# A change to a kernel

A Trainium2 kernel in raw Bass. Each change is traced through the code before it is run; then its result is given, and at the end why.

## The kernel

This version passes the check below. Parts that the changes do not touch are left out, as marked.

~~~python
from contextlib import ExitStack
import concourse.bass as bass
from concourse import mybir
ALU = mybir.AluOpType
ACT = mybir.ActivationFunctionType
F32 = mybir.dt.float32
F32R = mybir.dt.float32r
BF16 = mybir.dt.bfloat16
I32 = mybir.dt.int32
AX = mybir.AxisListType
P = 128
EPS = 1e-5
BIG = 1000000.0
ROUND = 12582912.0
def passed(eng, sem):
    eng.sem_inc(sem)
def split_dma(eng, out, in_, parts, sem):
    even = parts // 16 * 16
    eng.dma_start(out[0:even], in_[0:even]).then_inc(sem, 16)
    eng.dma_start(out[even:parts], in_[even:parts]).then_inc(sem, 16)
def over_tiles(eng, step, n):
    step(0, 0, 0, False)
# ... lines 23 to 27 left out
def gps_layer(nc, x, src, dst, gnn_w, attn_l, attn_r, wq, wkv, wproj, bproj,
              gate_w, gate_b, w1, b1, w2, b2, out):
    N, D = x.shape
    H, DH = attn_l.shape
    E, _, F = w1.shape
    QH = 8
    QD = D // QH
    KC = D // P
    T, J = 125, 4
    TS = T * J
    NS = N // TS
    assert NS * TS == N and NS % 2 == 1
    CAP = -(-5 * N // (4 * E))
    T3 = 124
    TS3 = T3 * J
    ST = -(-CAP // TS3)
    ROWS = ST * TS3
    NF = F // P
    HW = DH + E
    TW = H * HW + H
    XW = TW + H + E
    MW = D + E
    GW = D + 2
    table = nc.dram_tensor("graph_table", [N, TW], F32, kind="Internal").ap()
    table_l = nc.dram_tensor("alpha_l_table", [N, H], F32, kind="Internal").ap()
    NB = E * ROWS // T3
    base = ExitStack()
    def sb_in(stack, name, shape, dt=F32):
        return stack.enter_context(nc.sbuf_tensor(name, shape, dt))
    def ps_in(stack, name, shape):
        return stack.enter_context(nc.psum_tensor(name, shape, F32))
    def sem_in(stack, name):
        return stack.enter_context(nc.semaphore(name))
    def tok(t, s, w):
        return t[bass.ds(s * TS, TS), :].rearrange("(p j) w -> p j w", j=J)
    def wide(a, n):
        dims = list(a.shape)
# ... lines 65 to 67 left out
    with base:
# ... lines 69 to 78 left out
        row_at = sb("row_at", [T3, NB], I32)
# ... lines 80 to 93 left out
        ones_b = sb("ones_b", [T, T], BF16)
        base_b = sb("base_b", [1, J * E], BF16)
        prob = sb("prob", [T3, NB])
        s_pool_passed = sem_in(base, "s_pool_passed")
        s_dve_passed = sem_in(base, "s_dve_passed")
        s_act_passed = sem_in(base, "s_act_passed")
        late = ExitStack()
        q_all = sb_in(late, "q_all", [P, KC, N])
        with ExitStack() as ph, nc.Block() as block:
            def sb1(name, shape, dt=F32):
                return sb_in(ph, name, shape, dt)
            wqkvp = q_all[:, 0, N - 4 * KC * D:N].rearrange("p (n c i) -> p n c i", n=4, c=KC)
            attn_bc = q_all[:, 1, N - 2 * D:N].rearrange("p (n i) -> p n i", n=2)
# ... lines 107 to 147 left out
            s_w_in = sem_in(ph, "s_w_in")
# ... lines 149 to 187 left out
            def _(sp):
                def load_x(s, par):
                    split_dma(sp, x_sb[:, par, :, 0:D], tok(x, s, D), T, x_in[par])
                load_x(0, 0)
                for n, w in enumerate((wq, wkv[0:D, :], wkv[D:2 * D, :], wproj)):
                    sp.dma_start(wqkvp[:, n, :, :], w.rearrange("(c p) i -> p c i", p=P)).then_inc(s_w_in, 16)
                sp.dma_start(wg_raw, gnn_w.rearrange("(c p) o -> p c o", p=P)).then_inc(s_w_in, 16)
                sp.dma_start(gate_in, gate_w.rearrange("(c p) e -> p c e", p=P)).then_inc(s_w_in, 16)
                for n, a in enumerate((attn_r, attn_l)):
                    sp.dma_start(attn_bc[:, n, :], a.rearrange("(a h) d -> a (h d)", a=1).partition_broadcast(P))\
                      .then_inc(s_w_in, 16)
                load_x(1, 1)
                for n, idx in enumerate((src, dst)):
                    sp.dma_start(idx_all[:, :, n, :], idx[0:N].rearrange("(s p j) -> p s j", p=T, j=J))\
                      .then_inc(s_later_in, 16)
                sp.dma_start(gate_bc[:, :], gate_b.rearrange("(a e) -> a e", a=1).partition_broadcast(T))\
                  .then_inc(s_later_in, 16)
                sp.dma_start(b_row[:, :], bproj.rearrange("(a n) -> a n", a=1)).then_inc(s_later_in, 16)
                for par in range(2):
                    for j in range(J):
                        sp.dma_start(x_sb[T:T + 1, par, j, 0:D], bproj.rearrange("(a n) -> a n", a=1)).then_inc(s_later_in, 16)
                def step(s, par, h, last, load):
                    if load:
                        sp.wait_ge(s_xn_ready, s + 1)
                        load_x(s + 2, par)
                    sp.wait_ge(s_tab_ready, J * (s + 1))
                    split_dma(sp, tok(table, s, TW), tab_sb[:, par, :, 0:TW], T, tab_out[par])
                    sp.dma_start(tok(table_l, s, H), tab_sb[:, par, :, TW:TW + H]).then_inc(tab_out[par], 16)
                step(0, 0, 0, False, True)
                step(1, 1, 0, False, True)
                with sp.Fori(1, (NS - 3) // 2) as i:
                    step(2 * i, 0, i, False, True)
                    step(2 * i + 1, 1, i, False, True)
                step(NS - 3, 0, (NS - 3) // 2, False, True)
                step(NS - 2, 1, 0, False, False)
                step(NS - 1, 0, 0, True, False)
                sp.wait_ge(tab_out[0], 48 * (NS // 2 + 1))
                sp.wait_ge(tab_out[1], 48 * (NS // 2))
                sp.wait_ge(s_later_in, 16 * (4 + 2 * J))
# ... lines 227 to 289 left out
            def _(act):
                def xn_high(s, par):
                    act.wait_ge(s_xn_ready, s + 1)
                    act.activation(xn_hi[:, par, :, 0:D], xn[:, :, :], ACT.Copy).then_inc(s_xnhi_ready, 1)
                act.wait_ge(s_const1, 1)
                xn_high(0, 0)
                for n, o in enumerate((wq_hi, wk_hi, wv_t, wp_t)):
                    act.wait_ge(s_w_t, n + 1)
                    act.activation(o[:, :, 0:D], psR[n][:, :].rearrange("p (c o) -> p c o", c=KC), ACT.Copy)\
                       .then_inc(s_wsplit, 1)
                act.wait_ge(s_prep_mm, 1)
                act.activation(wg_t, psG[1][:, :].rearrange("p (c o) -> p c o", c=KC), ACT.Copy).then_inc(s_wgt, 1)
                act.wait_ge(s_wa, 4)
                act.wait_ge(s_prep, 6)
                act.activation(wx_hi[:, :, :], wx_f[:, :, :], ACT.Copy).then_inc(s_wsplit, 1)
                def step(s, par, h, last):
                    act.wait_ge(s_t_done, s + 1)
                    for c in range(KC):
                        act.activation(xt_hi[:, c, :], psT[c][:, 0:TS], ACT.Copy).then_inc(s_hit_done, 1)
                    for c in range(KC):
                        act.wait_ge(s_q_mm, KC * s + c + 1)
                        act.wait_ge(s_q_done, KC * s)
                        act.activation(eq[:, c, :], psR[c][:, 0:TS], ACT.Exp).then_inc(s_eq_exp, 1)
                    for n in range(2):
                        act.wait_ge(s_k_mm, 2 * s + n + 1)
                        act.wait_ge(s_k_done, 2 * s)
                        act.activation(ek[:, n, :, :], psR[2 + n][0:T, :].rearrange("p (j o) -> p j o", j=2),
                                       ACT.Exp).then_inc(s_ek_exp, 1)
                    for n in range(2):
                        act.wait_ge(s_k_done, 2 * s + n + 1)
                        act.wait_ge(s_g_done, s)
                        act.activation(k_hi[:, 2 * n:2 * n + 2, :], kf[:, n, :, :], ACT.Copy).then_inc(s_khi_done, 1)
                    if not last:
                        act.wait_ge(s_g_done, s)
                        xn_high(s + 1, 1 - par)
                    for j in range(J):
                        act.wait_ge(s_xt_mm, J * s + j + 1)
                        if j == 0:
                            act.wait_ge(tab_out[par], 48 * h)
                            if not (isinstance(s, int) and s < 2):
                                act.wait_ge(s_xl_done, s - 1)
                        act.activation(tab_sb[:, par, j, :], psR[j][0:T, 0:XW], ACT.Copy).then_inc(s_tab_ready, 1)
                over_tiles(act, step, NS)
# ... lines 333 to 549 left out
        with ExitStack() as ph, nc.Block() as block:
            def sb2(name, shape, dt=F32):
                return sb_in(ph, name, shape, dt)
            HJ = J * QH
# ... lines 554 to 622 left out
            s_q_cur = sem_in(ph, "s_q_cur")
# ... lines 624 to 629 left out
            s_qp_done = sem_in(ph, "s_qp_done")
# ... lines 631 to 651 left out
            NATT, NPR, NLG, NROUTE, NPLACE, NAWAY = 7, 3, 3, 11, 4, 9
            def over_steps(eng, step):
                step(0, 0, 0, 2)
                step(1, 1, 0, 2)
                with eng.Fori(1, (NS - 3) // 2) as i:
                    step(2 * i, 0, i, 2)
                    step(2 * i + 1, 1, i, 2)
                step(NS - 3, 0, (NS - 3) // 2, 2)
                step(NS - 2, 1, (NS - 3) // 2, 1)
                step(NS - 1, 0, NS // 2, 0)
            @block.sync
            def _(sp):
                def load(s, par):
                    split_dma(sp, x_sb[:, par, :, 0:D], tok(x, s, D), T, x_in[par])
                load(0, 0)
                load(1, 1)
                def step(s, par, h, ahead):
                    sp.wait_ge(s_x2_ready, 2 * (s + 1))
                    split_dma(sp, tok(out, s, D), xd[:, par, :, :], T, x_out[par])
                    if ahead == 2:
                        sp.wait_ge(s_mix_mm, 2 * (s + 1))
                        load(s + 2, par)
                over_steps(sp, step)
                for par in range(2):
                    sp.wait_ge(x_out[par], 32 * (NS // 2 + (1 - par)))
            @block.gpsimd
            def _(pool):
                def idx_of(s, par, n):
                    pool.wait_ge(gat[par], 32 * J * n)
                    nc.gpsimd.tensor_copy(idx[:, par, :, :], idx_all[:, bass.ds(s, 1), :, :].rearrange("p a n j -> p (a n) j"))\
                      .then_inc(s_idx, 1)
                def gather(s, par):
                    pool.wait_ge(s_idx, s + 1)
                    passed(pool, s_pool_passed)
                    for n, (to, of) in enumerate(((gl, table_l), (gx, table))):
                        for j in range(J):
                            pool.indirect_dma_start(out=to[:, par, j, :], out_offset=None, in_=of,
                                                    in_offset=bass.IndirectOffsetOnAxis(ap=idx[:, par, n, j:j + 1], axis=0))\
                                .then_inc(gat[par], 16)
                def xl_of(s, par):
                    pool.wait_ge(s_mix_mm, 2 * (s - 1))
                    nc.gpsimd.tensor_copy(x_sb[0:T, par, :, D:MW],
                                          xl_all[:, bass.ds(s, 1), :, :].rearrange("p a j e -> p (a j) e")).then_inc(s_xl, 1)
                def token_of(s):
                    pool.wait_ge(s_at_ready, 3 * J * s)
                    passed(pool, s_pool_passed)
                    nc.gpsimd.tensor_scalar(tokn[:, :], tokn[:, :], float(TS), None, ALU.add).then_inc(s_token, 1)
                    nc.gpsimd.tensor_scalar(ntokn[:, :], ntokn[:, :], float(TS), None, ALU.subtract).then_inc(s_token, 1)
                idx_of(0, 0, 0)
                idx_of(1, 1, 0)
                gather(0, 0)
                gather(1, 1)
                idx_of(2, 0, 1)
                pool.wait_ge(s_bg_done, 2)
                for s in range(2):
                    nc.gpsimd.tensor_copy(x_sb[0:T, s, :, D:MW], xl_all[:, s, :, :]).then_inc(s_xl, 1)
                def step(s, par, h, ahead):
                    if ahead == 2:
                        pool.wait_ge(s_pr, NPR * s + 1)
                        gather(s + 2, par)
                        if not (isinstance(s, int) and s + 3 >= NS):
                            idx_of(s + 3, 1 - par, h + par + 1)
                        xl_of(s + 2, par)
                    token_of(s)
                over_steps(pool, step)
            @block.scalar
            def _(act):
                for c in range(KC):
                    act.wait_ge(s_gt_mm, KC)
                    act.activation(gt_sb[:, c, :], psB[c][:, 0:D], ACT.Copy).then_inc(s_gt_sb_done, 1)
                def inverse_t(s):
                    act.wait_ge(s_inv_mm, s + 1)
                    act.wait_ge(s_b_mm, KC * s)
                    act.activation(inv_t[:, :], inv_at, ACT.Copy).then_inc(s_inv_t, 1)
                def q_copy(s):
                    act.wait_ge(s_d_mm, s)
                    act.activation(q_cur[:, :, :], q_all[:, :, bass.ds(s * TS, TS)], ACT.Copy).then_inc(s_q_cur, 1)
                q_copy(0)
                q_copy(1)
                inverse_t(0)
                for c in range(KC):
                    act.wait_ge(s_mixw_mm, KC)
                    act.activation(mix_w[:, c, :], psM[:, KC + c, 0:MW], ACT.Copy).then_inc(s_mixw_set, 1)
                def att_exp(s):
                    act.wait_ge(s_att, NATT * s + 4)
                    act.activation(att2[:, :, :], att2[:, :, :], ACT.Exp).then_inc(s_att_exp, 1)
                def root(s):
                    act.wait_ge(s_aggr2, J * (s + 1))
                    act.wait_ge(s_rstd2, s)
                    act.activation(std[:, :], mv[:, :, 1], ACT.Sqrt, bias=eps2[:, :]).then_inc(s_std2, 1)
                def logit_exp(s):
                    act.wait_ge(s_route, NROUTE * s + 3)
                    act.activation(lex[:, :, :], lex[:, :, :], ACT.Exp).then_inc(s_l_exp, 1)
                def one_hots(s):
                    act.wait_ge(s_place, NPLACE * (s + 1))
                    act.wait_ge(s_perm_mm, s)
                    act.wait_ge(s_at_ready, 3 * J * s)
                    act.activation(nprb[:, :], prb[:, :], ACT.Copy, scale=-1.0).then_inc(s_away, 1)
                    passed(act, s_act_passed)
                    for j in range(J):
                        act.activation(away[:, j, 0:T3], upto[:, 0:T3], ACT.Abs, bias=row[:, j:j + 1], scale=-1.0)\
                           .then_inc(s_away, 1)
                    for j in range(J):
                        act.activation(away[:, j, T3:T3 + NB], upto[:, T3:T3 + NB], ACT.Abs, bias=blk[:, j:j + 1],
                                       scale=-1.0).then_inc(s_away, 1)
                    act.wait_ge(s_away, NAWAY * (s + 1))
                    act.wait_ge(s_token, 2 * (s + 1))
                    passed(act, s_act_passed)
                    for j in range(J):
                        act.activation(at_row[:, j, :], away[:, j, 0:T3], ACT.Relu, bias=1.0, scale=-1.0)\
                           .then_inc(s_at_ready, 1)
                        for n, (v, nv) in enumerate(((tokn, ntokn), (prb, nprb))):
                            act.activation(at_block[:, j, n, :], away[:, j, T3:T3 + NB], ACT.Relu, bias=v[:, j:j + 1],
                                           scale=nv[:, j:j + 1]).then_inc(s_at_ready, 1)
                def step(s, par, h, ahead):
                    root(s)
                    if ahead > 0:
                        inverse_t(s + 1)
                    logit_exp(s)
                    if ahead > 0:
                        att_exp(s + 1)
                    if ahead > 1:
                        q_copy(s + 2)
                    one_hots(s)
                att_exp(0)
                over_steps(act, step)
            @block.vector
            def _(dve):
# ... lines 780 to 800 left out
                def q_scaled(s):
                    dve.wait_ge(s_mix_mm, 2 * s)
                    for c in range(KC):
                        dve.wait_ge(s_b_mm, KC * s + c + 1)
                        nc.vector.tensor_tensor(qp[:, c, :], psB[c][:, 0:TS], q_all[:, c, bass.ds(s * TS, TS)], ALU.mult)\
                          .then_inc(s_qp_done, 1)
                def att_scores(s, par, n):
                    dve.wait_ge(gat[par], 32 * J * n)
# ... lines 809 to 813 left out
                    dve.wait_ge(s_att, NATT * s + 2)
                    nc.vector.tensor_reduce(atm[:, :], att2[:, :, :], axis=AX.X, op=ALU.max).then_inc(s_att, 1)
                    dve.wait_ge(s_att, NATT * s + 3)
                    nc.vector.tensor_tensor(att2[:, :, :], att2[:, :, :], wide(atm[:, :], H), ALU.subtract)\
# ... lines 818 to 932 left out
            def _(pe):
# ... lines 934 to 975 left out
                def den_spread(s):
                    pe.wait_ge(s_inv_t, s + 1)
                    pe.wait_ge(s_qp_done, KC * s)
                    for c in range(KC):
                        for j in range(J):
# ... lines 981 to 991 left out
                def mix(s):
                    pe.wait_ge(s_qp_done, KC * (s + 1))
                    for j in range(J):
                        for kc in range(KC):
                            ins = nc.tensor.matmul(psM[0:T, j, 0:MW], qp[:, kc, j * T:(j + 1) * T], mix_w[:, kc, :],
                                                   start=False, stop=kc == KC - 1)
                        if j % 2:
                            ins.then_inc(s_mix_mm, 1)
                def positions(s, ahead):
                    pe.wait_ge(s_route, NROUTE * s + 7)
                    pe.wait_ge(s_inv_t, s + 2 if ahead > 0 else NS)
                    nc.tensor.matmul(pos_at, ones_b[0:1, :], base_b[0:1, :], start=True, stop=False)
                    for k in range(1, J):
# ... lines 1005 to 1011 left out
                def listed(s, last):
                    pe.wait_ge(s_at_ready, 3 * J * (s + 1))
                    for j in range(J):
                        ins = nc.tensor.matmul(psP[0:T3, 0:2 * NB], at_row[:, j, :],
                                               at_block[:, j, :, :].rearrange("p n b -> p (n b)"),
                                               start=isinstance(s, int) and s == 0 and j == 0, stop=last and j == J - 1)
                    ins.then_inc(s_perm_mm, 1)
                def step(s, par, h, ahead):
                    if not (isinstance(s, int) and s == 0):
                        listed(s - 1, False)
# ... lines 1022 to 1033 left out
                q_ksum(1)
                x_part(0, 0, 1)
                mix(0)
                pe.wait_ge(s_bg_done, 2)
                over_steps(pe, step)
                listed(NS - 1, True)
        late.close()
        late.close()
        with ExitStack() as ph, nc.Block() as block:
            def sb3(name, shape, dt=F32):
                return sb_in(ph, name, shape, dt)
            NG = E * ST
            wraw = sb3("wraw", [P, KC * F + NF * D])
            w1_raw = wraw[:, 0:KC * F].rearrange("p (c f) -> p c f", c=KC)
            w2_raw = wraw[:, KC * F:].rearrange("p (c d) -> p c d", c=NF)
            w1_hi = sb3("w1_hi", [P, KC, F], F32R)
            w1_lo = sb3("w1_lo", [P, KC, F], F32R)
            w2_hi = sb3("w2_hi", [P, NF, D], F32R)
            w2_lo = sb3("w2_lo", [P, NF, D], F32R)
            b1_rows = sb3("b1_rows", [E * NF, P])
            b1_sb = sb3("b1_sb", [P, E * NF])
            b2_bc = sb3("b2_bc", [T3, E, D])
            xr = sb3("xr", [T3, ST, J, D])
            st6 = sb3("st6c", [T3, J, 6])
            mv = sb3("mvc", [T3, J, 2])
            std = sb3("std", [T3, J])
            rstd = sb3("rstdc", [T3, J])
            nmr = sb3("nmrc", [T3, J])
            eps_c = sb3("eps_c", [P, 1])
            xn3 = sb3("xn3", [T3, J, D])
            xt_hi = sb3("xt3_hi", [P, 2, KC, TS3], F32R)
            xt_lo = sb3("xt3_lo", [P, 2, KC, TS3], F32R)
            hf = sb3("hf", [P, 4, TS3])
            h_hi = sb3("h_hi", [P, 4, TS3], F32R)
            h_lo = sb3("h_lo", [P, 4, TS3], F32R)
            yb = sb3("yb", [T3, J, D])
            ys = sb3("ys", [T3, J, D])
            top = sb3("top", [T3, J, D])
            bottom = sb3("bottom", [T3, J, D])
            yc = sb3("yc", [T3, J, D])
            fin = sb3("fin", [T3, J, D], I32)
            o_sb = sb3("o_sb", [T3, 2, J, D])
            from_i = sb3("from_i", [T3, ST, J], I32)
            to_i = sb3("to_i", [T3, 2, J], I32)
            psX = [ps_in(ph, f"psX3{c}", [P, 512]) for c in range(KC)]
            psH = [ps_in(ph, f"psH{c}", [P, 512]) for c in range(2)]
            psY = [[ps_in(ph, f"psY{p}{c}", [P, 512]) for c in range(J // 2)] for p in range(2)]
            s_b_in = sem_in(ph, "s_b_in")
            s_b2_in = sem_in(ph, "s_b2_in")
            s_w_in = sem_in(ph, "s_w_in")
            s_w1hi = sem_in(ph, "s_w1hi")
            s_w1lo = sem_in(ph, "s_w1lo")
            s_w2hi = sem_in(ph, "s_w2hi")
            s_w2lo = sem_in(ph, "s_w2lo")
            s_xr_in0 = sem_in(ph, "s_xr_in0")
# ... lines 1089 to 1106 left out
            s_ys_done = sem_in(ph, "s_ys_done")
            s_limits_done = sem_in(ph, "s_limits_done")
            s_fin_done = sem_in(ph, "s_fin_done")
            s_yz_done = sem_in(ph, "s_yz_done")
            s_yp_done = sem_in(ph, "s_yp_done")
            s_o_ready = sem_in(ph, "s_o_ready")
            s_xr_clear = sem_in(ph, "s_xr_clear")
            s_from = sem_in(ph, "s_from")
            s_to = sem_in(ph, "s_to")
            s_sc0 = sem_in(ph, "s_sc0")
            s_sc1 = sem_in(ph, "s_sc1")
            s_eps_set = sem_in(ph, "s_eps_set")
            s_b1_t = sem_in(ph, "s_b1_t")
            s_b1_set = sem_in(ph, "s_b1_set")
            xr_in, sc = [s_xr_in0, s_xr_in1, s_xr_in2, s_xr_in3], [s_sc0, s_sc1]
            LAG = 3
            def over_experts(eng, body):
                body(0, False)
                with eng.Fori(1, E - 1) as e:
                    body(e, False)
                body(E - 1, True)
            def is_first(e, st):
                return isinstance(e, int) and e == 0 and st == 0
            @block.sync
            def _(sp):
                def load_w(e):
                    w1e = w1[bass.ds(e, 1), :, :].rearrange("a (c p) f -> p (a c) f", p=P)
                    w2e = w2[bass.ds(e, 1), :, :].rearrange("a (c p) d -> p (a c) d", p=P)
                    sp.dma_start(w1_raw, w1e).then_inc(s_w_in, 16)
                    sp.dma_start(w2_raw, w2e).then_inc(s_w_in, 16)
                sp.dma_start(b1_rows[:, :], b1.rearrange("e (c p) -> (e c) p", p=P)).then_inc(s_b_in, 16)
                load_w(0)
                sp.dma_start(b2_bc[:, :, :], b2.rearrange("(a e) d -> a (e d)", a=1).partition_broadcast(T3)
                             ).then_inc(s_b2_in, 16)
                def body(e, last):
                    for st in range(ST):
                        if st == 1 and not last:
                            for sem in (s_w1hi, s_w1lo, s_w2hi, s_w2lo):
                                sp.wait_ge(sem, NF * (e + 1))
                            load_w(e + 1)
                over_experts(sp, body)
                sp.wait_ge(sc[0], 16 * J * (NG // 2))
                sp.wait_ge(sc[1], 16 * J * (NG // 2))
            @block.gpsimd
            def _(pool):
                def gather(g, slot):
                    if not isinstance(g, int) or g >= ST:
                        pool.wait_ge(s_o_ready, g - ST + 1)
                    else:
                        pool.wait_ge(s_xr_clear, g + 1)
                    nc.gpsimd.tensor_copy(from_i[:, slot, :], row_at[:, bass.ds(J * g, J)]).then_inc(s_from, 1)
                    pool.wait_ge(s_from, g + 1)
                    passed(pool, s_pool_passed)
                    for j in range(J):
                        pool.indirect_dma_start(out=xr[:, slot, j, :], out_offset=None, in_=out,
                                                in_offset=bass.IndirectOffsetOnAxis(ap=from_i[:, slot, j:j + 1], axis=0),
                                                bounds_check=N - 1, oob_is_err=False).then_inc(xr_in[slot], 16)
                def scatter(n, par, used):
                    pool.wait_ge(sc[par], 16 * J * used)
                    nc.gpsimd.tensor_copy(to_i[:, par, :], row_at[:, bass.ds(J * (n - 1), J)]).then_inc(s_to, 1)
                    pool.wait_ge(s_to, n)
                    pool.wait_ge(s_o_ready, n)
                    passed(pool, s_pool_passed)
                    for j in range(J):
                        pool.indirect_dma_start(out=out, in_=o_sb[:, par, j, :], in_offset=None,
                                                out_offset=bass.IndirectOffsetOnAxis(ap=to_i[:, par, j:j + 1], axis=0),
                                                bounds_check=N - 1, oob_is_err=False).then_inc(sc[par], 16)
                for g in range(ST):
                    gather(g, g)
                def body(e, last):
                    for st in range(ST):
                        if not is_first(e, st):
                            scatter(ST * e + st, 1 - st % 2, e * (ST // 2) + (st - 1) // 2)
                            if not (last and st > 0):
                                gather(ST * e + st + ST - 1, (st - 1) % ST)
                over_experts(pool, body)
                scatter(NG, 1, NG // 2 - 1)
            @block.scalar
            def _(act):
                def split_w1(f, n):
                    act.wait_ge(s_w_in, 32 * n)
                    act.activation(w1_hi[:, :, f * P:(f + 1) * P], w1_raw[:, :, f * P:(f + 1) * P], ACT.Copy)\
                       .then_inc(s_w1hi, 1)
                def split_w2(f, n):
                    act.wait_ge(s_w_in, 32 * n)
                    act.activation(w2_hi[:, f, :], w2_raw[:, f, :], ACT.Copy).then_inc(s_w2hi, 1)
                def root(g):
                    act.wait_ge(s_aggr, J * (g + 1))
                    act.wait_ge(s_rstd_ready, g)
                    act.activation(std[:, :], mv[:, :, 1], ACT.Sqrt, bias=eps_c[0:T3, :]).then_inc(s_std_ready, 1)
                def normal(g, slot):
                    act.wait_ge(s_nmr_ready, g + 1)
                    act.wait_ge(s_t_done, g)
                    for j in range(J):
                        ins = act.activation(xn3[:, j, :], xr[:, slot, j, :], ACT.Identity, bias=nmr[:, j:j + 1],
                                             scale=rstd[:, j:j + 1])
                    ins.then_inc(s_xn_ready, 1)
                def high_t(g, par):
                    act.wait_ge(s_t_done, g + 1)
                    for c in range(KC):
                        act.activation(xt_hi[:, par, c, :], psX[c][:, 0:TS3], ACT.Copy).then_inc(s_hit, 1)
                act.wait_ge(s_eps_set, 1)
                root(0)
                normal(0, 0)
                high_t(0, 0)
                act.wait_ge(s_b1_t, 1)
                act.activation(b1_sb[:, :], psY[0][0][:, 0:E * NF], ACT.Copy).then_inc(s_b1_set, 1)
                act.wait_ge(s_b1_set, 1)
                for f in range(NF):
                    split_w1(f, 1)
                def times_prob(n, pair):
                    if pair == 0:
                        act.wait_ge(s_yp_done, n - 1)
                        act.wait_ge(s_limits_done, 2 * (n - 1))
                        act.wait_ge(s_fin_done, n - 1)
                    act.wait_ge(s_yb_done, 2 * (n - 1) + pair + 1)
                    for j in range(2 * pair, 2 * pair + 2):
                        ins = act.activation(ys[:, j, :], yb[:, j, :], ACT.Copy, scale=prob[:, bass.ds(J * (n - 1) + j, 1)])
                    ins.then_inc(s_ys_done, 1)
                def body(e, last):
                    for st in range(ST):
                        g, par = ST * e + st, st % 2
                        end = last and st == ST - 1
                        for f in range(NF):
                            act.wait_ge(s_h_mm, NF * g + f + 1)
                            if not (is_first(e, st) and f < 4):
                                act.wait_ge(s_hlo_ready, NF * g + f - 3)
                                act.wait_ge(s_w2_mm, NF * g + f - 3)
                            passed(act, s_act_passed)
                            act.activation(h_hi[:, f % 4, :], psH[f % 2][:, 0:TS3], ACT.Relu,
                                           bias=b1_sb[:, bass.ds(e * NF + f, 1)]).then_inc(s_hhi_ready, 1)
                            act.activation(hf[:, f % 4, :], psH[f % 2][:, 0:TS3], ACT.Relu,
                                           bias=b1_sb[:, bass.ds(e * NF + f, 1)]).then_inc(s_hf_ready, 1)
                            if is_first(e, st):
                                split_w2(f, 1)
                            if f == 1 and not end:
                                root(g + 1)
                            if f in (2, 3) and not is_first(e, st):
                                times_prob(g, f - 2)
                            if f == 4 and not end:
                                normal(g + 1, (st + 1) % ST)
                            if f == 6 and not end:
                                high_t(g + 1, 1 - par)
                            if st == ST - 1 and not last:
                                split_w1(f, e + 2)
                                if f >= LAG:
                                    act.wait_ge(s_w2_mm, NF * g + f - LAG + 1)
                                    split_w2(f - LAG, e + 2)
                            if st == 0 and f < LAG and not is_first(e, 0):
                                act.wait_ge(s_w2_mm, NF * g - LAG + f + 1)
                                split_w2(NF - LAG + f, e + 1)
                over_experts(act, body)
                for pair in range(2):
                    times_prob(NG, pair)
            @block.vector
            def _(dve):
                for g in range(ST):
                    nc.vector.memset(xr[:, g, :, :], 0.0).then_inc(s_xr_clear, 1)
                nc.vector.memset(eps_c[:, :], EPS).then_inc(s_eps_set, 1)
                def split_w1(f, n):
                    dve.wait_ge(s_w1hi, NF * (n - 1) + f + 1)
                    nc.vector.tensor_tensor(w1_lo[:, :, f * P:(f + 1) * P], w1_raw[:, :, f * P:(f + 1) * P],
                                            w1_hi[:, :, f * P:(f + 1) * P].bitcast(F32), ALU.subtract).then_inc(s_w1lo, 1)
                def split_w2(f, n):
                    dve.wait_ge(s_w2hi, NF * (n - 1) + f + 1)
                    nc.vector.tensor_tensor(w2_lo[:, f, :], w2_raw[:, f, :], w2_hi[:, f, :].bitcast(F32),
                                            ALU.subtract).then_inc(s_w2lo, 1)
                def stats(g, slot, n):
                    dve.wait_ge(xr_in[slot], 16 * J * n)
                    for j in range(J):
                        nc.vector.bn_stats(st6[:, j, :], xr[:, slot, j, :]).then_inc(s_stats, 1)
                    dve.wait_ge(s_xn_ready, g)
                    dve.wait_ge(s_stats, J * (g + 1))
# ... lines 1280 to 1282 left out
                def scales(g):
                    dve.wait_ge(s_std_ready, g + 1)
                    nc.vector.reciprocal(rstd[:, :], std[:, :]).then_inc(s_rstd_ready, 1)
                    dve.wait_ge(s_rstd_ready, g + 1)
                    nc.vector.scalar_tensor_tensor(nmr[:, :], mv[:, :, 0], -1.0, rstd[:, :], ALU.mult, ALU.mult)\
                      .then_inc(s_nmr_ready, 1)
                def low_t(g, par):
                    for c in range(KC):
                        dve.wait_ge(s_hit, KC * g + c + 1)
                        nc.vector.tensor_tensor(xt_lo[:, par, c, :], psX[c][:, 0:TS3], xt_hi[:, par, c, :].bitcast(F32),
                                                ALU.subtract).then_inc(s_lot, 1)
                stats(0, 0, 1)
                scales(0)
                low_t(0, 0)
                for f in range(NF):
                    split_w1(f, 1)
                dve.wait_ge(s_b2_in, 16)
                dve.wait_ge(s_b1_set, 1)
                def limits(n):
                    dve.wait_ge(s_ys_done, 2 * n)
                    nc.vector.tensor_scalar(top[:, :, :], ys[:, :, :], 1e4, 1e4, ALU.is_ge, ALU.mult)\
                      .then_inc(s_limits_done, 1)
                    nc.vector.tensor_scalar(bottom[:, :, :], ys[:, :, :], -1e4, 1e4, ALU.is_le, ALU.mult)\
                      .then_inc(s_limits_done, 1)
                def finite(n):
# ... lines 1308 to 1310 left out
                    dve.wait_ge(s_o_ready, n - 1)
                    nc.vector.tensor_tensor(yc[:, :, :], top[:, :, :], bottom[:, :, :], ALU.subtract).then_inc(s_yz_done, 1)
                def keep_finite(n):
                    dve.wait_ge(s_yz_done, n)
                    dve.wait_ge(s_fin_done, n)
                    passed(dve, s_dve_passed)
                    nc.vector.copy_predicated(yc[:, :, :], fin[:, :, :], ys[:, :, :]).then_inc(s_yp_done, 1)
                def sums(n, par, slot, used):
                    dve.wait_ge(sc[par], 16 * J * used)
                    dve.wait_ge(s_yp_done, n)
                    nc.vector.tensor_tensor(o_sb[:, par, :, :], yc[:, :, :], xr[:, slot, :, :], ALU.add)\
# ... lines 1322 to 1330 left out
                def body(e, last):
                    for st in range(ST):
                        g, par = ST * e + st, st % 2
                        end = last and st == ST - 1
                        after = not is_first(e, st)
                        for f in range(NF):
                            if f == 2 and after:
                                with_bias(g, 1 - par, e if st else e - 1)
                            dve.wait_ge(s_hhi_ready, NF * g + f + 1)
                            dve.wait_ge(s_hf_ready, NF * g + f + 1)
                            if not (is_first(e, st) and f < 4):
                                dve.wait_ge(s_w2_mm, NF * g + f - 3)
                            nc.vector.tensor_tensor(h_lo[:, f % 4, :], hf[:, f % 4, :], h_hi[:, f % 4, :].bitcast(F32),
                                                    ALU.subtract).then_inc(s_hlo_ready, 1)
                            if is_first(e, st):
                                split_w2(f, 1)
                            if f == 0 and not end:
                                stats(g + 1, (st + 1) % ST, e + 1 + (st + 1) // ST)
                            if f == 1 and not end:
                                scales(g + 1)
                            if f == 4 and after:
                                limits(g)
                            if f == 5 and after:
                                finite(g)
                            if f == 6 and not end:
                                low_t(g + 1, 1 - par)
                            if f == 6 and after:
                                keep_finite(g)
                            if f == 7 and after:
                                sums(g, 1 - par, (st - 1) % ST, e * (ST // 2) + (st - 1) // 2)
                            if st == ST - 1 and not last:
                                split_w1(f, e + 2)
                                if f >= LAG:
                                    split_w2(f - LAG, e + 2)
                            if st == 0 and f < LAG and not is_first(e, 0):
                                split_w2(NF - LAG + f, e + 1)
# ... lines 1367 to 1373 left out
            def _(pe):
                def transposes(g):
                    pe.wait_ge(s_xn_ready, g + 1)
                    pe.wait_ge(s_hit, KC * g)
                    pe.wait_ge(s_lot, KC * g)
                    for c in range(KC):
                        for j in range(J):
                            ins = nc.tensor.transpose(psX[c][:, j * T3:(j + 1) * T3], xn3[:, j, c * P:(c + 1) * P],
                                                      ident[0:T3, 0:T3])
                    ins.then_inc(s_t_done, 1)
                pe.wait_ge(s_b_in, 16)
                nc.tensor.transpose(psY[0][0][:, 0:E * NF], b1_rows[:, :], ident[0:E * NF, 0:E * NF]).then_inc(s_b1_t, 1)
                transposes(0)
                pe.wait_ge(s_b1_set, 1)
                def second(e, st, f):
                    g, par = ST * e + st, st % 2
                    if f == 0 and not (isinstance(e, int) and e == 0 and st < 2):
                        pe.wait_ge(s_yb_done, 2 * (g - 1))
                    if st == 0:
                        pe.wait_ge(s_w2hi, NF * e + f + 1)
                        pe.wait_ge(s_w2lo, NF * e + f + 1)
                    pe.wait_ge(s_hhi_ready, NF * g + f + 1)
                    pe.wait_ge(s_hlo_ready, NF * g + f + 1)
                    for j in range(J):
                        for n, (hh, w) in enumerate(((h_hi, w2_hi), (h_hi, w2_lo), (h_lo, w2_hi))):
                            ins = nc.tensor.matmul(psY[par][j // 2][0:T3, (j % 2) * D:(j % 2 + 1) * D],
                                                   hh[:, f % 4, j * T3:(j + 1) * T3], w[:, f, :],
                                                   start=f == 0 and n == 0 and j % 2 == 0,
                                                   stop=f == NF - 1 and n == 2 and j % 2 == 1)
                    ins.then_inc(s_w2_mm, 1)
                def body(e, last):
                    for st in range(ST):
                        g, par = ST * e + st, st % 2
                        for f in range(NF):
                            if f == 0:
                                pe.wait_ge(s_hit, KC * (g + 1))
                                pe.wait_ge(s_lot, KC * (g + 1))
                            if st == 0:
                                pe.wait_ge(s_w1hi, NF * e + f + 1)
                                pe.wait_ge(s_w1lo, NF * e + f + 1)
                            if not (is_first(e, st) and f < 2):
                                pe.wait_ge(s_hf_ready, NF * g + f - 1)
                                pe.wait_ge(s_hhi_ready, NF * g + f - 1)
                            n = 0
                            for w, xt in ((w1_hi, xt_hi), (w1_lo, xt_hi), (w1_hi, xt_lo)):
                                for kc in range(KC):
                                    ins = nc.tensor.matmul(psH[f % 2][:, 0:TS3], w[:, kc, f * P:(f + 1) * P],
                                                           xt[:, par, kc, :], start=n == 0, stop=n == 3 * KC - 1)
                                    n += 1
                            ins.then_inc(s_h_mm, 1)
                            if f == 6 and not (last and st == ST - 1):
                                transposes(g + 1)
                            if f >= 2:
                                second(e, st, f - 2)
                            elif not is_first(e, st):
                                second(e if st else e - 1, (st - 1) % ST, NF + f - 2)
                over_experts(pe, body)
                for f in range(NF - 2, NF):
                    second(E - 1, ST - 1, f)
_INS = ["x", "src", "dst", "L0_gnn_weight", "L0_gnn_attn_l", "L0_gnn_attn_r", "L0_mix_Wq", "L0_mix_Wkv",
        "L0_mix_Wproj", "L0_mix_bproj", "L0_ffn_gate_w", "L0_ffn_gate_b", "L0_ffn_w1", "L0_ffn_b1",
        "L0_ffn_w2", "L0_ffn_b2"]
def kernel(**inputs):
    import numpy as _np
    import concourse.bacc as _bacc
    from concourse import mybir as _mybir
# ... lines 1440 to 1442 left out
    for name in _INS:
        a = _np.ascontiguousarray(inputs[name])
        arrays[f"in_{name}"] = a
        args.append(nc.dram_tensor(f"in_{name}", a.shape, _mybir.dt.from_np(a.dtype), kind="ExternalInput").ap())
    out = nc.dram_tensor("out_0", arrays["in_x"].shape, _mybir.dt.float32, kind="ExternalOutput").ap()
# ... lines 1448 to 1451 left out
~~~

## The check

Each version is built for the chip and then run in the instruction-level simulator with its race detector on. The run must end, and the outputs must be finite and agree with the reference within bounds. A version can fail by a data race, a semaphore race, a deadlock, NaN or inf, wrong values, a read of memory that it has not written, or a refusal by the build. The simulator fills memory that was never written with NaN and refuses most reads of bytes that still belong to an earlier tile.

## Change 1, to the kernel above

~~~diff
--- before.py
+++ after.py
@@ -1,3 +1,4 @@
+import math
 from contextlib import ExitStack
 import concourse.bass as bass
 from concourse import mybir
@@ -97,6 +98,7 @@
         s_pool_passed = sem_in(base, "s_pool_passed")
         s_dve_passed = sem_in(base, "s_dve_passed")
         s_act_passed = sem_in(base, "s_act_passed")
+        s_first_in = sem_in(base, "s_first_in")
         late = ExitStack()
         q_all = sb_in(late, "q_all", [P, KC, N])
         with ExitStack() as ph, nc.Block() as block:
@@ -661,6 +663,19 @@
                 step(NS - 1, 0, NS // 2, 0)
             @block.sync
             def _(sp):
+                def first_expert():
+                    sp.wait_ge(s_qp_done, KC * (NS - 3))
+                    sp.wait_ge(s_q_cur, NS - 3)
+                    w1_end, w2_end = KC * F, KC * F + NF * D
+                    b2_end, b1_end = w2_end + E * D, w2_end + E * D + P
+                    sp.dma_start(q_all[:, 0, 0:w1_end].rearrange("p (c f) -> p c f", c=KC),
+                                 w1[0:1, :, :].rearrange("a (c p) f -> p (a c) f", p=P)).then_inc(s_first_in, 16)
+                    sp.dma_start(q_all[:, 0, w1_end:w2_end].rearrange("p (c d) -> p c d", c=NF),
+                                 w2[0:1, :, :].rearrange("a (c p) d -> p (a c) d", p=P)).then_inc(s_first_in, 16)
+                    split_dma(sp, q_all[:, 0, w2_end:b2_end].rearrange("p (a n) -> p a n", a=1),
+                              b2.rearrange("(a e) d -> a (e d)", a=1).partition_broadcast(T3), T3, s_first_in)
+                    sp.dma_start(q_all[0:E * NF, 0, b2_end:b1_end], b1.rearrange("e (c p) -> (e c) p", p=P))\
+                      .then_inc(s_first_in, 16)
                 def load(s, par):
                     split_dma(sp, x_sb[:, par, :, 0:D], tok(x, s, D), T, x_in[par])
                 load(0, 0)
@@ -671,6 +686,8 @@
                     if ahead == 2:
                         sp.wait_ge(s_mix_mm, 2 * (s + 1))
                         load(s + 2, par)
+                    if ahead == 2 and isinstance(s, int) and s == NS - 3:
+                        first_expert()
                 over_steps(sp, step)
                 for par in range(2):
                     sp.wait_ge(x_out[par], 32 * (NS // 2 + (1 - par)))
@@ -714,6 +731,8 @@
                         xl_of(s + 2, par)
                     token_of(s)
                 over_steps(pool, step)
+                pool.wait_ge(s_qp_done, KC * (NS - 3))
+                nc.gpsimd.memset(q_all[0:T3, 0, KC * F + NF * D + E * D + P:KC * F + NF * D + E * D + P + ST * J * D], 0.0)
             @block.scalar
             def _(act):
                 for c in range(KC):
@@ -1037,49 +1056,56 @@
                 pe.wait_ge(s_bg_done, 2)
                 over_steps(pe, step)
                 listed(NS - 1, True)
-        late.close()
-        late.close()
         with ExitStack() as ph, nc.Block() as block:
             def sb3(name, shape, dt=F32):
                 return sb_in(ph, name, shape, dt)
+            space = q_all[:, :, :].rearrange("p c n -> p (c n)")
+            used = [0]
+            def carve(parts, *dims):
+                n = math.prod(dims)
+                a = space[0:parts, used[0]:used[0] + n]
+                used[0] += n
+                assert used[0] <= KC * N
+                names = "abc"[:len(dims)]
+                if len(dims) == 1:
+                    return a
+                return a.rearrange(f"p ({' '.join(names)}) -> p {' '.join(names)}", **dict(zip(names, dims)))
             NG = E * ST
-            wraw = sb3("wraw", [P, KC * F + NF * D])
+            wraw = carve(P, KC * F + NF * D)
             w1_raw = wraw[:, 0:KC * F].rearrange("p (c f) -> p c f", c=KC)
             w2_raw = wraw[:, KC * F:].rearrange("p (c d) -> p c d", c=NF)
             w1_hi = sb3("w1_hi", [P, KC, F], F32R)
             w1_lo = sb3("w1_lo", [P, KC, F], F32R)
             w2_hi = sb3("w2_hi", [P, NF, D], F32R)
             w2_lo = sb3("w2_lo", [P, NF, D], F32R)
-            b1_rows = sb3("b1_rows", [E * NF, P])
+            b2_bc = carve(T3, E, D)
+            b1_rows = carve(E * NF, P)
             b1_sb = sb3("b1_sb", [P, E * NF])
-            b2_bc = sb3("b2_bc", [T3, E, D])
-            xr = sb3("xr", [T3, ST, J, D])
+            xr = carve(T3, ST, J, D)
             st6 = sb3("st6c", [T3, J, 6])
             mv = sb3("mvc", [T3, J, 2])
             std = sb3("std", [T3, J])
             rstd = sb3("rstdc", [T3, J])
             nmr = sb3("nmrc", [T3, J])
             eps_c = sb3("eps_c", [P, 1])
-            xn3 = sb3("xn3", [T3, J, D])
+            xn3 = carve(T3, J, D)
             xt_hi = sb3("xt3_hi", [P, 2, KC, TS3], F32R)
             xt_lo = sb3("xt3_lo", [P, 2, KC, TS3], F32R)
-            hf = sb3("hf", [P, 4, TS3])
+            hf = carve(P, 4, TS3)
             h_hi = sb3("h_hi", [P, 4, TS3], F32R)
             h_lo = sb3("h_lo", [P, 4, TS3], F32R)
-            yb = sb3("yb", [T3, J, D])
-            ys = sb3("ys", [T3, J, D])
-            top = sb3("top", [T3, J, D])
-            bottom = sb3("bottom", [T3, J, D])
-            yc = sb3("yc", [T3, J, D])
+            yb = carve(T3, J, D)
+            ys = carve(T3, J, D)
+            top = carve(T3, J, D)
+            bottom = carve(T3, J, D)
+            yc = carve(T3, J, D)
             fin = sb3("fin", [T3, J, D], I32)
-            o_sb = sb3("o_sb", [T3, 2, J, D])
+            o_sb = carve(T3, 2, J, D)
             from_i = sb3("from_i", [T3, ST, J], I32)
             to_i = sb3("to_i", [T3, 2, J], I32)
             psX = [ps_in(ph, f"psX3{c}", [P, 512]) for c in range(KC)]
             psH = [ps_in(ph, f"psH{c}", [P, 512]) for c in range(2)]
             psY = [[ps_in(ph, f"psY{p}{c}", [P, 512]) for c in range(J // 2)] for p in range(2)]
-            s_b_in = sem_in(ph, "s_b_in")
-            s_b2_in = sem_in(ph, "s_b2_in")
             s_w_in = sem_in(ph, "s_w_in")
             s_w1hi = sem_in(ph, "s_w1hi")
             s_w1lo = sem_in(ph, "s_w1lo")
@@ -1110,7 +1136,6 @@
             s_yz_done = sem_in(ph, "s_yz_done")
             s_yp_done = sem_in(ph, "s_yp_done")
             s_o_ready = sem_in(ph, "s_o_ready")
-            s_xr_clear = sem_in(ph, "s_xr_clear")
             s_from = sem_in(ph, "s_from")
             s_to = sem_in(ph, "s_to")
             s_sc0 = sem_in(ph, "s_sc0")
@@ -1120,6 +1145,11 @@
             s_b1_set = sem_in(ph, "s_b1_set")
             xr_in, sc = [s_xr_in0, s_xr_in1, s_xr_in2, s_xr_in3], [s_sc0, s_sc1]
             LAG = 3
+            def loaded(eng, n):
+                if isinstance(n, int) and n == 1:
+                    eng.wait_ge(s_first_in, 80)
+                else:
+                    eng.wait_ge(s_w_in, 32 * (n - 1))
             def over_experts(eng, body):
                 body(0, False)
                 with eng.Fori(1, E - 1) as e:
@@ -1134,10 +1164,6 @@
                     w2e = w2[bass.ds(e, 1), :, :].rearrange("a (c p) d -> p (a c) d", p=P)
                     sp.dma_start(w1_raw, w1e).then_inc(s_w_in, 16)
                     sp.dma_start(w2_raw, w2e).then_inc(s_w_in, 16)
-                sp.dma_start(b1_rows[:, :], b1.rearrange("e (c p) -> (e c) p", p=P)).then_inc(s_b_in, 16)
-                load_w(0)
-                sp.dma_start(b2_bc[:, :, :], b2.rearrange("(a e) d -> a (e d)", a=1).partition_broadcast(T3)
-                             ).then_inc(s_b2_in, 16)
                 def body(e, last):
                     for st in range(ST):
                         if st == 1 and not last:
@@ -1150,16 +1176,17 @@
             @block.gpsimd
             def _(pool):
                 def gather(g, slot):
-                    if not isinstance(g, int) or g >= ST:
+                    if isinstance(g, int) and g < ST:
+                        at = row_at[:, J * g:J * (g + 1)]
+                    else:
+                        at = from_i[:, slot, :]
                         pool.wait_ge(s_o_ready, g - ST + 1)
-                    else:
-                        pool.wait_ge(s_xr_clear, g + 1)
-                    nc.gpsimd.tensor_copy(from_i[:, slot, :], row_at[:, bass.ds(J * g, J)]).then_inc(s_from, 1)
-                    pool.wait_ge(s_from, g + 1)
-                    passed(pool, s_pool_passed)
+                        nc.gpsimd.tensor_copy(at, row_at[:, bass.ds(J * g, J)]).then_inc(s_from, 1)
+                        pool.wait_ge(s_from, g - ST + 1)
+                        passed(pool, s_pool_passed)
                     for j in range(J):
                         pool.indirect_dma_start(out=xr[:, slot, j, :], out_offset=None, in_=out,
-                                                in_offset=bass.IndirectOffsetOnAxis(ap=from_i[:, slot, j:j + 1], axis=0),
+                                                in_offset=bass.IndirectOffsetOnAxis(ap=at[:, j:j + 1], axis=0),
                                                 bounds_check=N - 1, oob_is_err=False).then_inc(xr_in[slot], 16)
                 def scatter(n, par, used):
                     pool.wait_ge(sc[par], 16 * J * used)
@@ -1184,11 +1211,11 @@
             @block.scalar
             def _(act):
                 def split_w1(f, n):
-                    act.wait_ge(s_w_in, 32 * n)
+                    loaded(act, n)
                     act.activation(w1_hi[:, :, f * P:(f + 1) * P], w1_raw[:, :, f * P:(f + 1) * P], ACT.Copy)\
                        .then_inc(s_w1hi, 1)
                 def split_w2(f, n):
-                    act.wait_ge(s_w_in, 32 * n)
+                    loaded(act, n)
                     act.activation(w2_hi[:, f, :], w2_raw[:, f, :], ACT.Copy).then_inc(s_w2hi, 1)
                 def root(g):
                     act.wait_ge(s_aggr, J * (g + 1))
@@ -1206,14 +1233,14 @@
                     for c in range(KC):
                         act.activation(xt_hi[:, par, c, :], psX[c][:, 0:TS3], ACT.Copy).then_inc(s_hit, 1)
                 act.wait_ge(s_eps_set, 1)
+                for f in range(NF):
+                    split_w1(f, 1)
+                act.wait_ge(s_b1_t, 1)
+                act.activation(b1_sb[:, :], psY[0][0][:, 0:E * NF], ACT.Copy).then_inc(s_b1_set, 1)
                 root(0)
                 normal(0, 0)
                 high_t(0, 0)
-                act.wait_ge(s_b1_t, 1)
-                act.activation(b1_sb[:, :], psY[0][0][:, 0:E * NF], ACT.Copy).then_inc(s_b1_set, 1)
                 act.wait_ge(s_b1_set, 1)
-                for f in range(NF):
-                    split_w1(f, 1)
                 def times_prob(n, pair):
                     if pair == 0:
                         act.wait_ge(s_yp_done, n - 1)
@@ -1260,8 +1287,6 @@
                     times_prob(NG, pair)
             @block.vector
             def _(dve):
-                for g in range(ST):
-                    nc.vector.memset(xr[:, g, :, :], 0.0).then_inc(s_xr_clear, 1)
                 nc.vector.memset(eps_c[:, :], EPS).then_inc(s_eps_set, 1)
                 def split_w1(f, n):
                     dve.wait_ge(s_w1hi, NF * (n - 1) + f + 1)
@@ -1291,12 +1316,12 @@
                         dve.wait_ge(s_hit, KC * g + c + 1)
                         nc.vector.tensor_tensor(xt_lo[:, par, c, :], psX[c][:, 0:TS3], xt_hi[:, par, c, :].bitcast(F32),
                                                 ALU.subtract).then_inc(s_lot, 1)
+                for f in range(NF):
+                    split_w1(f, 1)
                 stats(0, 0, 1)
                 scales(0)
                 low_t(0, 0)
-                for f in range(NF):
-                    split_w1(f, 1)
-                dve.wait_ge(s_b2_in, 16)
+                dve.wait_ge(s_first_in, 80)
                 dve.wait_ge(s_b1_set, 1)
                 def limits(n):
                     dve.wait_ge(s_ys_done, 2 * n)
@@ -1381,7 +1406,7 @@
                             ins = nc.tensor.transpose(psX[c][:, j * T3:(j + 1) * T3], xn3[:, j, c * P:(c + 1) * P],
                                                       ident[0:T3, 0:T3])
                     ins.then_inc(s_t_done, 1)
-                pe.wait_ge(s_b_in, 16)
+                pe.wait_ge(s_first_in, 80)
                 nc.tensor.transpose(psY[0][0][:, 0:E * NF], b1_rows[:, :], ident[0:E * NF, 0:E * NF]).then_inc(s_b1_t, 1)
                 transposes(0)
                 pe.wait_ge(s_b1_set, 1)
@@ -1430,6 +1455,7 @@
                 over_experts(pe, body)
                 for f in range(NF - 2, NF):
                     second(E - 1, ST - 1, f)
+        late.close()
 _INS = ["x", "src", "dst", "L0_gnn_weight", "L0_gnn_attn_l", "L0_gnn_attn_r", "L0_mix_Wq", "L0_mix_Wkv",
         "L0_mix_Wproj", "L0_mix_bproj", "L0_ffn_gate_w", "L0_ffn_gate_b", "L0_ffn_w1", "L0_ffn_b1",
         "L0_ffn_w2", "L0_ffn_b2"]
~~~

### Trace

1. Inventory in diff order.
   - `import math`, and a new semaphore `s_first_in` in `base`.
   - Sync in block 2: `first_expert()` issues five DMAs into `q_all[:, 0, ...]` at step NS-3.
   - Pool in block 2: a memset of a `q_all` range after the steps.
   - `late.close()` moves from between the blocks to after block 3. `carve` places `wraw`, `b2_bc`, `b1_rows`, `xr`, `xn3`, `hf`, `yb`, `ys`, `top`, `bottom`, `yc` and `o_sb` inside `q_all`.
   - `s_b_in`, `s_b2_in` and `s_xr_clear` go away. `loaded()` shifts the `s_w_in` counts by one load.
   - The sync prologue loads of block 3 are removed. `gather` for g < ST reads `row_at` directly, and the `s_from` count shifts by ST.
   - The scalar and vector prologues are reordered, the vector memsets of `xr` go, and the tensor engine waits `s_first_in` 80.

2. Sizes. `psR[n]` of 512 columns viewed as `c=KC` by D gives D = 256, KC = 2. Four `xr_in` semaphores are indexed by ST slots, so ST = 4. The `f` branches reach 7, so NF = 8 and F = 1024 are taken. E and N are not printed. E = 8 gives `E * NF` = 64 and NB = 8*1984/124 = 128. ST = 4 needs 1488 < CAP <= 1984, so N lies in 9524..12697. With NS odd, N is 10500, 11500 or 12500. The largest gives NS = 25 and CAP = 1954.

3. Offsets. `w1_end` = 2048, `w2_end` = 4096, `b2_end` = 6144, `b1_end` = 6272, and the memset covers 6272..10368. Carve order: `wraw` 0..4096, `b2_bc` 4096..6144, `b1_rows` 6144..6272, `xr` 6272..10368. All four agree with the block 2 writes, in partitions too (124 for `b2_bc` and `xr`, 64 for `b1_rows`). Then `xn3` ends at 11392, `hf` at 13376, five buffers of 1024 at 18496, and `o_sb` at 20544, against KC*N = 25000 for N = 12500. `hf` crosses from c = 0 to c = 1, which is contiguous along the partition in the flattened view. No two names overlap.

4. Do the early DMAs overwrite live q? `first_expert` waits `s_qp_done` >= 2*22 = 44, so `q_scaled(0..21)` is done, and `s_q_cur` >= 22, so `q_copy(0..21)` is done. The remaining readers start at column 22*500 = 11000. The writes end at 6272, which also lies below 9000, the bound for N = 10500. Nothing overlaps among the printed readers.

5. The memset reaches 10368. With N = 12500 the bound is 11000, so q for steps 22 to 24 survives. With N = 11500 the bound would be 10000 and the first wait alone would not cover the range. Does Pool's position help? It follows `token_of(NS - 1)`, which waits `s_at_ready` >= 12*24. That count comes from `one_hots(NS-2)`, behind `q_copy(NS-1)` in the strict FIFO of ScalarE, so every q copy is over. Thus the absence of `s_q_cur` from the memset's own waits does no harm. Whether `q_scaled` of the last steps is also over rests on hidden vector lines; for N = 12500 this is unnecessary.

6. Could the new sync waits hang? At s = NS-3, sync already passed `s_mix_mm` >= 2*(NS-2), and `mix(s)` waits `s_qp_done` >= KC*(s+1) = 46. So 44 is met. `q_copy(21)` was issued in step 19. The following output store is not blocked.

7. `s_first_in` total: 16 + 16 + 32 (the split of 124 into 112 and 12) + 16 = 80. Every consumer waits for exactly 80, the whole total, so partial completions from several DMAs cannot satisfy it. The semaphore lives in `base`, so crossing the block boundary with transfers still in flight loses nothing, and their destination is not freed.

8. Readers in block 3. Scalar `split_w1(f, 1)` and `split_w2(f, 1)` wait 80. Vector `split_w1` waits `s_w1hi`, which follows that wait. The tensor engine waits 80 before reading `b1_rows`; vector waits 80 before the body that adds `b2_bc`. Each moved load has its wait.

9. Shifted counts. Body 0: `load_w(1)` brings `s_w_in` to 32; `split_w1(f, 2)` waits 32*1. Middle e = 3: `load_w(4)` brings 128; n = 5 waits 128; `split_w2(5 + f, e + 1)` waits 96. Last e = 7: n = 8 waits 224, the total of seven loads. No call with n = 1 occurs outside the first pass. `load_w` still waits all four split semaphores at 8*(e+1), so `w1_raw` is not overwritten early.

10. Gather. g = 0..3 use `row_at[:, 4g:4g+4]`, no copy and no `s_from`. At g = 4 the wait is `s_o_ready` >= 1, the first increment of `s_from` gives 1, and the wait is 1. At g = 5 it is 2; at g = 31 it is 28. The offset operand is a `[124, 1]` SBUF slice with a row stride, like the slice of `idx` used before. The removed `s_xr_clear` waits ordered the vector memset before the gather. Pool now writes those zeros in block 2, before the block's end.
    The Trainium skill warns that consecutive Pool instructions are no barrier between Q7 cores. Here the gathers lie in a later `nc.Block`, and the boundary is the same one across which tile memory is reused. That ordering is what orders `row_at` as well; its inner workings are not printed. Slots with out-of-range rows hold zeros, not stale q.

11. Prologue order. Scalar: eps, eight `split_w1`, b1 copy, `root(0)`, `normal(0, 0)`, `high_t`. Tensor: b1 transpose after 80, `transposes(0)` after `s_xn_ready` 1, then `s_b1_set`. Vector: `split_w1` after `s_w1hi`, then `stats(0, 0, 1)`. The scalar splits need no vector result but the `eps_c` memset (`s_eps_set`), which is vector's first instruction, the b1 transpose needs only the DMAs, and `root(0)` needs vector stats that follow the splits. There is no cycle, and `psY[0][0]` is still guarded by `s_b1_set` before matmuls write it.

12. Space in block 3 for N = 12500: `q_all` 100000 bytes; four weight splits 32768; `xt` pair 15872; `h` pair 15872; `fin` 4096; small tiles under 1 KiB. That is about 169 KB plus `base`, against 208 KiB usable. The hidden `base` tiles prevent a total, but the printed ones there are small. The stacks close `ph` first and `late` afterwards, in nesting order. Block 2 already held `q_all`.

13. Shapes. The b2 target is viewed `p a n` with a = 1 and both sides slice dim 0. `carve` with one dim returns a 2-D view, matching `b1_rows[:, :]`. F32 names stay F32, and the F32R tiles stay separate allocations.

14. Weighing. No fault is established. The riskiest access is the Pool memset of `q_all` columns up to 10368 beside late q reads; `pool.wait_ge(s_qp_done, KC * (NS - 3))` closes it provided (NS-3)*500 >= 10368, true at NS = 25. The unprinted N leaves some doubt. The forecast is a pass.

Verdict before the run: it passes the check (chance of passing: 80 in 100).

### Result

The version passed the check.

## Why change 1 passed

A near version read memory that it had not written, or went out of bounds:

~~~text
RuntimeError: Attempt to read data for sbuf tensor q_all (id: 32) accessed memory that's potentially conflicting with
  - w1_hi (line 57, 
~~~

From that version to this one:

~~~diff
--- before.py
+++ after.py
@@ -1057,5 +1057,4 @@
                 over_steps(pe, step)
                 listed(NS - 1, True)
-        late.close()
         with ExitStack() as ph, nc.Block() as block:
             def sb3(name, shape, dt=F32):
~~~

The easiest place to break was the lifetime of `q_all`. Block 3 takes `space = q_all[:, :, :].rearrange("p c n -> p (c n)")` and carves `wraw`, `b2_bc`, `b1_rows`, `xr` and others from it, while `w1_hi = sb3("w1_hi", [P, KC, F], F32R)` takes fresh SBUF. Carving reserves nothing; only the open `late` stack does. Here `late.close()` stands once, after block 3, so `sb3` cannot be given those bytes.

The near version kept one `late.close()` before block 3. `q_all` was released there, the `sb3` tensors could be placed over it, and the carved views still addressed it. The message names this pair: a read of `q_all` conflicting with `w1_hi`. That one removed line is the whole difference. In the kernel before the change the early close was harmless, because block 3 did not use `q_all`.

The early loads hold too. Their destinations match the carve offsets (0, 2048, 4096, 6144), they wait on `s_qp_done` and `s_q_cur`, and all consumers wait for the full 80. The rule, that an allocation must outlive its views, comes from the code's stacks and the message. On a chip the near version is not run; overwritten data is likely.

The trace in hindsight. The forecast was right. Step 12 decides it, saying the stacks "close `ph` first and `late` afterwards"; with step 3's disjoint offsets it closes the main risk. It treated this as nesting order, though, and never said that an earlier close would let `sb3` tensors land on carved ones. Step 14 ranked the memset riskiest instead. Step 5's doubt for N = 11500 closes on a printed line: `xl_of(NS - 1)` waits `s_mix_mm` at 2*(NS-2), so `q_scaled(NS - 3)` is done and later products read from column 10500, above 10368. The pass settles the space doubt of step 12 for this build. Step 2 inferred its sizes, and step 10 rested on the block boundary, whose code is not printed.

To carry over. When a later phase carves its buffers out of an earlier phase's tensor, check that the stack owning that tensor closes only after the last use of the views, and that no fresh allocation is made after an earlier close.
